# A change to a kernel

A Trainium2 kernel in raw Bass. Each change is traced through the code before it is run; then its result is given, and at the end why.

## The inputs

From the reference program:

~~~python
kernel_name = 'mk_conv_attn_hybrid_d2_conv_nchw512_r2_a7524b'
~~~

The reference program's inputs, by name, type and shape:

~~~text
x: float32 [2, 256, 32, 32]
L0_conv_norm_w: float32 [256]
L0_conv_norm_b: float32 [256]
L0_conv_wq: float32 [256, 256]
L0_conv_bq: float32 [256]
L0_conv_wk: float32 [256, 256]
L0_conv_bk: float32 [256]
L0_conv_wv: float32 [256, 256]
L0_conv_bv: float32 [256]
L0_conv_wp: float32 [256, 256]
L0_conv_bp: float32 [256]
L1_attn_Wq: float32 [256, 256]
L1_attn_bq: float32 [256]
L1_attn_Wk: float32 [256, 256]
L1_attn_bk: float32 [256]
L1_attn_Wv: float32 [256, 256]
L1_attn_bv: float32 [256]
L1_attn_Wo: float32 [256, 256]
L1_attn_bo: float32 [256]
L1_ffn_Wg: float32 [256, 8]
L1_ffn_bg: float32 [8]
L1_ffn_W1: float32 [8, 256, 384]
L1_ffn_b1: float32 [8, 384]
L1_ffn_W2: float32 [8, 384, 256]
L1_ffn_b2: float32 [8, 256]
~~~

## The kernel

This version passes the check below. Parts that the changes do not touch are left out, as marked.

~~~python
from contextlib import ExitStack
import numpy as np
import concourse.bass as bass
from concourse import mybir
ALU = mybir.AluOpType
ACT = mybir.ActivationFunctionType
AX_X = mybir.AxisListType.X
F32 = mybir.dt.float32
F16 = mybir.dt.float16
U32 = mybir.dt.uint32
P = 128
B = 2
C = 256
CC = C // P
N = 1024
NT = N // P
HALF = N // 2
QUARTER = N // 4
HEADS = 8
DK = C // HEADS
TOPK = int(2 * np.log(N))
GROUP = C // 32
E = 8
H = 384
HC = H // P
T = B * N
TT = T // P
TILES = 2 * TT + E - 1
EPS_CONV = 1e-6
EPS_TOK = 1e-5
ATT_SCALE = 1.0 / 16
SPEC_SCALE = 1.0 / 32
ODD, EVEN = 4 * HALF, 2 * QUARTER
TAB = ODD + 2 * EVEN
def split16(a):
    hi = a.astype(np.float16)
    return hi, (a - hi.astype(np.float64)).astype(np.float16)
def dft_constants():
# ... lines 39 to 53 left out
    def forward(parts, length):
        m = np.concatenate(parts, 0).T
        return m.reshape(length // P, P, -1).transpose(1, 0, 2).reshape(P, -1)
    def inverse(parts):
        return np.stack(parts, 1).reshape(P, -1)
    fwd = np.concatenate([forward(o0 + o1, HALF), forward(e, QUARTER), forward(z, QUARTER)], 1)
    inv = np.concatenate([inverse(io0 + io1), inverse(ie), inverse(iz)], 1)
# ... lines 61 to 63 left out
    consts = np.concatenate([
        np.eye(P), (p[:, None] // GROUP == p[None, :] // GROUP) / float(GROUP),
        pair_mask, np.tile(np.arange(E), (P, 1)),
# ... lines 67 to 72 left out
    route[:, 2 * TILES + TT:] = np.tile(np.arange(TT) > 0, E)
    token = P * np.arange(TT)[None, :] + p[:, None]
    const16 = np.concatenate([np.eye(P), p[:, None] < p[None, :], np.ones((P, P)), np.tile(p, (P, 1)), token, token], 1)
    return {
        "const_f16": const16.astype(np.float16), "route_f32": route,
        "const_f32": consts, "inv_f32": inv.astype(np.float32),
# ... lines 79 to 81 left out
def conv_attn_moe_kernel(nc, g, out, debug=None):
    with ExitStack() as ctx:
        def sb(name, shape, dt=F32):
            return ctx.enter_context(nc.sbuf_tensor(name, shape, dt))
        def sem(name):
            return ctx.enter_context(nc.semaphore(name))
        def view(region, at_kb, dims, dt):
            size = int(np.prod(dims)) * (2 if dt == F32 else 1)
            flat = region[:, int(at_kb * 512):int(at_kb * 512) + size]
            if dt == F32:
                flat = flat.bitcast(F32)
            names = "abc"[:len(dims)]
            return flat.rearrange(f"p ({' '.join(names)}) -> p {' '.join(names)}", **dict(zip(names[1:], dims[1:]))) \
                if len(dims) > 1 else flat
        ps = ctx.enter_context(nc.psum_tensor("ps", [P, 8, 512], F32))
# ... lines 97 to 109 left out
        def odd(tab, k):
            return tab[:, 512 * k:512 * (k + 1)]
        def even(tab, which, k):
            o = ODD + which * EVEN + QUARTER * k
            return tab[:, o:o + QUARTER]
        late = sb("late", [P, 12 * 1024], F16)
        wraw = view(late, 0, [8, CC * C], F32)
        def raw(which, chunk):
            return wraw[:, which, chunk * C:(chunk + 1) * C]
        WQ, WK, WV, WP = range(4)
        prep = sb("prep", [P, 3 * 1024 + 256], F16)
        wpT = view(prep, 0, [CC, C], F32)
        A = [view(prep, 2 + i, [CC, C], F16) for i in range(2)]
        UW = [view(prep, 4 + 1.25 * i, [CC, C + 1], F16) for i in range(2)]
        gq = sb("gq", [P, CC])
        ub = [sb(f"ub_{i}", [1, C + 1], F16) for i in "hl"]
        qkvW = [sb(f"qkvW_{i}", [P, CC, 3 * C], F16) for i in "hl"]
        woW = [sb(f"woW_{i}", [P, CC, C], F16) for i in "hl"]
        cols = sb("cols", [P, 5, CC])
        NW, NB, BQ, BK, BV = range(5)
        bp_all = sb("bp_all", [P, C])
        bo_all = sb("bo_all", [P, C])
        qkv_row = sb("qkv_row", [1, 3 * C])
        bg_all = sb("bg_all", [P, E])
        l0 = sb("l0", [P, 24 * 1024], F16)
        x_sb = [view(l0, 24 * b, [CC, N], F32) for b in range(B)]
        h = [[view(l0, 24 * b + 8 + 4 * i, [CC, N], F16) for i in range(2)] for b in range(B)]
        z = [[view(l0, 24 * b + 16 + 4 * i, [CC, N], F16) for i in range(2)] for b in range(B)]
        bn = sb("bn", [P, B * CC, 2, 6])
        mv = sb("mv", [P, B * CC, 2])
        gn = sb("gn", [P, 8, B * CC])
        inv32 = view(l0, 24, [TAB], F32)
        inv = [sb("inv_hi_sb", [P, TAB], F16), sb("inv_lo_sb", [P, TAB], F16)]
        tiles = sb("tiles", [P, 8 * 1024], F16)
        prob = view(tiles, 0, [2, N], F32)
        Pt = [view(tiles, 8 + 4 * i, [2, N], F16) for i in range(2)]
        uT = sb("uT", [P, 2, C + 1])
        u = [sb(f"u_{i}", [P, 2, C], F16) for i in "hl"]
        sm = sb("sm", [P, 5, B * NT])
        t1 = sb("t1", [P, B, NT, C])
        tst = sb("tst", [P, NT, 6])
        tmv = sb("tmv", [P, NT, 2])
        trs = sb("trs", [P, 3, NT])
        work = sb("work", [P, 8 * 1024], F16)
        h32 = view(work, 0, [2, N], F32)
        xn = view(work, 0, [NT, C], F32)
        xf32 = [view(work, 8, [NT, C], F32), view(tiles, 4, [NT, C], F32)]
        ub32 = view(work, 8, [C + 1], F32)[0:1, :]
        xf = [view(work, 4 * i, [NT, C], F16) for i in range(2)]
        xhat = [view(work, 8 + 4 * i, [CC, N], F16) for i in range(2)]
        fold = [view(l0, 16, [4, C], F32), view(tiles, 0, [4, C], F32)]
        prod = [[view(l0, 16 + 4 * i, [4, C], F32) for i in range(2)], [view(work, 4 * i, [4, C], F32) for i in range(2)]]
        prod_pool = [[view(l0, 4 * i, [4, C], F32) for i in range(2)], [view(work, 8 + 4 * i, [4, C], F32) for i in range(2)]]
        qk = sb("qk", [P, NT, 2 * C])
        val = [sb(f"val{b}", [P, NT, C]) for b in range(B)]
        cs = sb("cs", [P, 8, 4 * HEADS])
        spec = sb("spec", [P, 2, 4 * HEADS])
        dspace = [[view(l0, 4 * i, [N], F32) for i in range(4)], [view(tiles, 4 * i, [N], F32) for i in range(4)]]
        even32 = [view(l0, 16, [4, QUARTER], F32), view(work, 0, [4, QUARTER], F32)]
        top = sb("top", [HEADS, 24])
        wT = [sb(f"wT_{i}", [P, NT * HEADS], F16) for i in "hl"]
        by_sum = sb("by_sum", [HEADS, HEADS])
        w32 = cs[:, :, :].rearrange("p a b -> p (a b)")
        wh = sb("wh", [P, 5, 4 * HEADS])
        wh_raw = sb("wh_raw", [P, NT * HEADS])
        Y32 = view(late, 0, [NT, C], F32)
        Y = [view(late, 8 + 4 * i, [NT, C], F16) for i in range(2)]
        cx32 = view(late, 0, [CC, N], F32)
        cx = [view(late, 16 + 4 * i, [CC, N], F16) for i in range(2)]
        yn = qk[:, :, 0:C]
        ehalf = [view(l0, 16, [CC, 3 * QUARTER], F32), view(work, 0, [CC, 3 * QUARTER], F32)]
        RING, FIRST = [], {}
        SPLIT = 3
        def ring(name, n, taker, high=0):
            FIRST.setdefault(name, len(RING))
            RING.extend([(taker, high, name)] * n)
        def step_fills(n):
            ring(f"U{n}", 1, "A")
            if n in (1, 2):
                ring("gn1", 1, "V")
            if 1 <= n <= 4:
                ring(f"attnW{n - 1}", 1, "V", 1)
            if n in (6, 7):
                ring(f"G1_{n - 6}", 2, "V", 1)
            if n in (14, 15):
                ring(f"D0_{n - 14}", 2, "V", 1)
        for args in [("gn0", 1, "V"), ("wpT", 1, "V"), ("gn0", 1, "V"), ("A", 1, "V", 1), ("small", 1, "V"),
                     ("G0_0", 2, "V", 1), ("G0_1", 2, "V", 1), ("UW", 1, "V", 1)]:
            ring(*args)
        for n in range(B * NT):
            step_fills(n)
        PHASE2 = len(RING)
        for args in [("Q0", 2 * NT, "A"), ("D1_0", 2, "V", 1), ("D1_1", 2, "V", 1), ("C0", 2, "V"), ("Q1", 2 * SPLIT, "A"),
# ... lines 203 to 206 left out
        def bank_of(f):
            if f < len(RING0):
                return RING0[f]
            return RING1[f % 2] if f < PHASE2 else RING2[(f - PHASE2) % 8]
        def bank(f):
            return ps[:, bank_of(f), :]
        def taken_count(f):
            return sum(t == RING[f][0] for t, _, _ in RING[:f + 1])
        def high_count(f):
            return sum(hi for _, hi, _ in RING[:f + 1])
        filled, v_taken, a_taken, high_made = sem("filled"), sem("v_taken"), sem("a_taken"), sem("high_made")
        sums_full, sums_taken = sem("sums_full"), sem("sums_taken")
        def fills(name):
            return [f for f, (_, _, n) in enumerate(RING) if n == name]
        def wait_taken(eng, f):
            eng.wait_ge(v_taken if RING[f][0] == "V" else a_taken, taken_count(f))
# ... lines 223 to 234 left out
        yn_ready, t_bo = sem("yn_ready"), sem("t_bo")
        crossed, wh_ready, vi_weighed = sem("crossed"), sem("wh_ready"), sem("vi_weighed")
        v_step = sem("v_step")
        root_ready = sem("root_ready")
        out_sem = sem("out_sem")
        consts_made = sem("consts_made")
        ACTV = nc.scalar.activation
        V, PL, PE = nc.vector, nc.gpsimd, nc.tensor
        xrows = nc.dram_tensor("token_rows_dram", (T, 2 * C), F16).ap()
        yrows = nc.dram_tensor("expert_rows_dram", (2 * T + TILES * P, C), F32).ap()
# ... lines 245 to 247 left out
        ident16, before, all_ones, iota128 = (const16[:, k * P:(k + 1) * P] for k in range(4))
# ... lines 249 to 254 left out
        b1_sb = sb("b1_sb", [P, E, HC])
        b2_all = qk[:, :, C:2 * C]
        stage = [view(prep, 3 * i, [CC * H], F32) for i in range(2)]
        experts = view(l0, 0, [E, 4 * CC * H], F16)
# ... lines 259 to 268 left out
        slot_u = view(work, 5.5, [3, 2 * TT], F32).bitcast(U32)
        onehot_p = view(tiles, 8, [2 * TT, P], F16)
        hot = view(tiles, 5, [2 * TT, TILES], F16)
        onehot_t = view(tiles, 0, [2 * TT, 2 * TILES], F16)
        pf, at_row = view(work, 6, [5, TILES], F32), view(work, 7.75, [3, TILES], F32)
        idx = sb("idx", [P, 2, TILES], U32)
# ... lines 275 to 279 left out
        def out_part(q):
            return outT[:, (q // 4) * CC:(q // 4 + 1) * CC, (q % 4) * 2 * P:(q % 4 + 1) * 2 * P]
        def out_bank(n):
            return ps[:, n, :].rearrange("p (k t) -> p k t", k=CC)
# ... lines 284 to 297 left out
        OUT_PAIRS = ((0, 1), (2, 3), (6,), (4, 5), (7,))
        POOL_PAIRS, TURN_ORDER = (1, 5), (0, 2, 1, 3, 4, 6, 5, 7)
# ... lines 300 to 308 left out
        def _(sp):
            for b in range(B):
                for k in range(CC):
                    sp.dma_start(x_sb[b][:, k, :], g["x"][b].rearrange("(k p) a b -> k p (a b)", p=P)[k]).then_inc(x_in[b * CC + k], 16)
                if b == 0:
                    sp.dma_start(const[:, :], g["const_f32"]).then_inc(const_in, 16)
                    for n, name in enumerate(["L0_conv_norm_w", "L0_conv_norm_b", "L0_conv_bq", "L0_conv_bk", "L0_conv_bv"]):
                        sp.dma_start(cols[:, n, :], g[name].rearrange("(k p) -> p k", p=P), allow_slow_non_contiguous=True).then_inc(small_in, 16)
            for i, name in enumerate(["fwd_hi", "fwd_lo"]):
                sp.dma_start(fwd[i][:, :], g[name]).then_inc(fwd_in, 16)
            for i, name in enumerate(["inv_hi", "inv_lo"]):
                sp.dma_start(inv[i][:, :], g[name]).then_inc(inv_in, 16)
            sp.wait_ge(sums_full, B * NT)
# ... lines 322 to 325 left out
            def stage_load(n):
                if n == 0:
                    sp.wait_ge(filled, FIRST[f"U{B * NT - 1}"] + 1)
                if n >= 2:
                    sp.wait_ge(we_low, n - 1)
                w = g["L1_ffn_W2" if n % 2 else "L1_ffn_W1"][n // 2].rearrange("(k p) h -> p k h", p=P)
                sp.dma_start(stage[n % 2].rearrange("p (k h) -> p k h", k=HC if n % 2 else CC), w).then_inc(stage_in[n % 2], 16)
# ... lines 333 to 356 left out
            for pairs in OUT_PAIRS:
                b, of = pairs[0] // 4, slice(pairs[0] % 4 * 2 * P, (pairs[-1] % 4 + 1) * 2 * P)
                sp.wait_ge(out_taken, 1 + max(TURN_ORDER.index(q) for q in pairs))
                if TURN_ORDER[-1] in pairs:
# ... lines 361 to 364 left out
        def _(pool):
            PL.memset(half_neg[:, :], -0.5).then_inc(consts_made, 1)
            PL.memset(mean_of_all[:, :], 1.0 / C).then_inc(consts_made, 1)
            pool.dma_start(bp_all[:, :], g["L0_conv_bp"].partition_broadcast(P)).then_inc(late_in, 16)
            pool.dma_start(bo_all[:, :], g["L1_attn_bo"].partition_broadcast(P)).then_inc(late_in, 16)
            pool.dma_start(bg_all[:, :], g["L1_ffn_bg"].partition_broadcast(P)).then_inc(late_in, 16)
            for n, name in enumerate(["bq", "bk", "bv"]):
                pool.dma_start(qkv_row[:, n * C:(n + 1) * C], g[f"L1_attn_{name}"].rearrange("(a n) -> a n", a=1)).then_inc(late_in, 16)
            pool.wait_ge(consts_made, 2)
            def group_root(b):
                wait_taken(pool, fills(f"gn{b}")[1])
                PL.tensor_tensor(gn[:, 3, b * CC:(b + 1) * CC], gn[:, 5, b * CC:(b + 1) * CC], half_neg[:, 0:CC], ALU.pow).then_inc(root_ready, 1)
            group_root(0)
            def rstd(n):
                pool.wait_ge(var_ready, n + 1)
                PL.tensor_tensor(trs[:, 1, :], trs[:, 0, :], half_neg[:, :], ALU.pow).then_inc(rstd_ready, 1)
            for n in range(B * NT):
                if n in (4, 5):
                    k = n - 4
                    pool.wait_ge(h1_high, k + 1)
                    PL.tensor_tensor(h[1][1][:, k, :], h32[:, k, :], h[1][0][:, k, :], ALU.subtract).then_inc(h1_low, 1)
                pool.wait_ge(p_high, n + 1)
                if n >= 2:
                    pool.wait_ge(sums_full, n - 1)
                PL.tensor_tensor(Pt[1][:, n % 2, :], prob[:, n % 2, :], Pt[0][:, n % 2, :], ALU.subtract).then_inc(p_low, 1)
                if n == 1:
                    group_root(1)
                if n == 8:
                    rstd(0)
            def expert_low(n):
                pool.wait_ge(we_high, n + 1)
                o = (n % 2) * 2 * CC * H
                PL.tensor_tensor(experts[:, E - 1 - n // 2, o + CC * H:o + 2 * CC * H], stage[n % 2],
                                 experts[:, E - 1 - n // 2, o:o + CC * H], ALU.subtract).then_inc(we_low, 1)
            def rows_low(b):
                pool.wait_ge(row_high, b + 1)
                js = slice(0, NT if b else NT // 2)
                PL.tensor_tensor(yn16[b][:, js, C:2 * C], yn[:, js, :], yn16[b][:, js, 0:C], ALU.subtract).then_inc(row_low, 1)
            def cross_products(b):
                wait_taken(pool, fills(f"Q{b}")[-1])
                for n, (qi, ki) in enumerate([(1, 0), (0, 1)]):
                    PL.tensor_tensor(prod_pool[b][n], qk[:, qi::2, 0:C], qk[:, ki::2, C:2 * C], ALU.mult).then_inc(crossed, 1)
            def weigh_imaginary(b):
                pool.wait_ge(wh_ready, b + 1)
                vi = val[b][:, 1::2, :].rearrange("p a (h d) -> p a h d", d=DK)
                for n, row in enumerate((4, 3)):
                    w = wh[:, row, :].rearrange("p (a h) -> p a h", h=HEADS).unsqueeze(3).to_broadcast([P, 4, HEADS, DK])
                    PL.tensor_tensor(prod_pool[b][n].rearrange("p a (h d) -> p a h d", d=DK), vi, w, ALU.mult).then_inc(vi_weighed, 1)
            def context_low(b):
                pool.wait_ge(cx_high, 3 * b + 1)
                PL.tensor_tensor(cx[1][:, 0, :], cx32[:, 0, :], cx[0][:, 0, :], ALU.subtract).then_inc(cx_low0, 1)
            def residual_bias(b):
                pool.wait_ge(xf32_ready, 2 * b + 2)
                PL.tensor_tensor(t1[:, b, :, :], t1[:, b, :, :], bo_all[:, :].unsqueeze(1).to_broadcast([P, NT, C]), ALU.add).then_inc(t_bo, 1)
            rstd(1)
            cross_products(0)
            residual_bias(0)
            residual_bias(1)
            weigh_imaginary(0)
            cross_products(1)
            for n in range(4):
                expert_low(n)
            context_low(0)
            for n in range(4, 8):
                expert_low(n)
            weigh_imaginary(1)
            for n in range(8, 10):
                expert_low(n)
            rstd(2)
            for n in range(10, 12):
                expert_low(n)
            context_low(1)
            rows_low(0)
            rstd(3)
            for n in range(12, 14):
                expert_low(n)
            rows_low(1)
            pool.wait_ge(hot_ready, 1)
            PL.tensor_tensor(onehot_t[:, :, 0:TILES], hot, token_id.unsqueeze(2).to_broadcast([P, 2 * TT, TILES]), ALU.mult).then_inc(hot_weighed, 1)
            for n in range(14, 2 * E):
                expert_low(n)
            pool.wait_ge(row_out, 16 * B)
            pool.wait_ge(idx_ready, 1)
            for i in range(TILES + 7):
                if i == 7:
                    pool.wait_ge(idx_ready, 2)
                if i < TILES:
                    if i >= 6:
                        pool.wait_ge(x_turned, i - 5)
                    pool.indirect_dma_start(gx[:, i % 6, :], None, xrows, bass.IndirectOffsetOnAxis(idx[:, 0, i:i + 1], 0)).then_inc(gathered[i % 6], 16)
                s = i - 7
                if s >= 0:
                    pool.wait_ge(y_taken, s + 1)
                    pool.indirect_dma_start(yrows, bass.IndirectOffsetOnAxis(idx[:, 1, s:s + 1], 0), ysb[:, s % 4, :], None).then_inc(scattered[s % 4], 16)
            for n, q in enumerate(POOL_PAIRS):
                pool.wait_ge(weighed, n + 1)
                js = slice(2 * q, 2 * q + 2)
                PL.tensor_tensor(ygot[:, 0, js, :], ygot[:, 0, js, :], ygot[:, 1, js, :], ALU.add).then_inc(pool_added, 1)
                pool.wait_ge(pool_added, n + 1)
                PL.tensor_tensor(tt[:, js, :], tt[:, js, :], ygot[:, 0, js, :], ALU.add).then_inc(pool_combined, 1)
        @block.scalar
        def _(act):
            for n, name in enumerate(["wq", "wk", "wv", "wp"]):
                act.dma_start(wraw[:, n, :].rearrange("p (k c) -> p k c", k=CC),
                              g[f"L0_conv_{name}"].rearrange("(k p) c -> p k c", p=P)).then_inc(w_in, 16)
            for n, name in enumerate(["Wq", "Wk", "Wv", "Wo"]):
                act.dma_start(wraw[:, 4 + n, :].rearrange("p (k c) -> p k c", k=CC),
                              g[f"L1_attn_{name}"].rearrange("(k p) c -> p k c", p=P)).then_inc(aw_in, 16)
            def make_high(f, dst, src, **kw):
                act.wait_ge(filled, f + 1)
                ACTV(dst, src, ACT.Identity, **kw).then_inc(high_made, 1)
            def take(f, dst, src, **kw):
                act.wait_ge(filled, f + 1)
                ACTV(dst, src, ACT.Identity, **kw).then_inc(a_taken, 1)
            def attn_weight_high(w):
                f = FIRST[f"attnW{w}"]
                dst = woW[0][:, :, :] if w == 3 else qkvW[0][:, :, w * C:(w + 1) * C]
                make_high(f, dst, bank(f).rearrange("p (k c) -> p k c", k=CC))
            def normalise(b):
                act.wait_ge(affine_ready, b + 1)
                if b:
                    act.wait_ge(h0_low, CC)
                for k in range(CC):
                    q = b * CC + k
                    ACTV(h32[:, k, :], x_sb[b][:, k, :], ACT.Identity, bias=gn[:, 7, q:q + 1],
                         scale=gn[:, 6, q:q + 1]).then_inc(h32_ready, 1)
            def z_high(b, m):
                wait_taken(act, FIRST["small"])
                for half in range(2):
                    f = FIRST[f"G{b}_{m}"] + half
                    make_high(f, z[b][0][:, m, half * 512:(half + 1) * 512], bank(f), bias=gq[:, m:m + 1])
            def x_high(b, m):
                for k in range(2):
                    f = FIRST[f"D{b}_{m}"] + k
                    make_high(f, xhat[0][:, m, k * 512:(k + 1) * 512], bank(f))
            def xf_hi(b):
                for i, part in enumerate((slice(0, 4), slice(4, 8))):
                    act.wait_ge(xf32_ready, 2 * b + i + 1)
                    ACTV(xf[0][:, part, :], xf32[b][:, part, :], ACT.Identity).then_inc(xf_high, 1)
            def take_qkv(b, chunks=range(NT)):
                for k in range(2 * chunks[0], 2 * chunks[-1] + 2):
                    f = fills(f"Q{b}")[k]
                    if k == 0 and b:
                        act.wait_ge(spec_ready, b)
                    dst = qk[:, k // 2, :] if k % 2 == 0 else val[b][:, k // 2, :]
                    take(f, dst, bank(f)[:, 0:512 if k % 2 == 0 else 256])
            def delays(b):
                act.wait_ge(peak_ready, b + 1)
                ACTV(dspace[b][2][0:HEADS, :], dspace[b][0][0:HEADS, :], ACT.Exp, bias=top[:, 16:17], scale=1.0 / (N * DK)).then_inc(exp_ready, 1)
            def y_hi(b):
                for i in range(2):
                    act.wait_ge(y_ready, 2 * b + i + 1)
                    ACTV(Y[0][:, i::2, :], Y32[:, i::2, :], ACT.Identity).then_inc(y_high, 1)
            def cx_hi(b):
                wait_taken(act, FIRST[f"I{b}"] + 1)
                ACTV(cx[0][:, 0, :], cx32[:, 0, :], ACT.Identity).then_inc(cx_high, 1)
                for i, half in enumerate((slice(0, HALF), slice(HALF, N))):
                    if i == 0:
                        act.wait_ge(cx_half, b + 1)
                    else:
                        wait_taken(act, FIRST[f"I{b}"] + 3)
                    ACTV(cx[0][:, 1, half], cx32[:, 1, half], ACT.Identity).then_inc(cx_high, 1)
            def expert_high(n):
                act.wait_ge(stage_in[n % 2], 16 * (n // 2 + 1))
# ... lines 529 to 534 left out
                if n == 12:
                    wait_taken(act, fills("gate0")[1])
                o = (n % 2) * 2 * CC * H
                ACTV(experts[:, E - 1 - n // 2, o:o + CC * H], stage[n % 2], ACT.Identity).then_inc(we_high, 1)
# ... lines 539 to 548 left out
            def turned_tokens(b, parts=range(4)):
                for k in parts:
                    f = fills(f"YT{b}")[k]
                    take(f, tT[b][:, :, k * 2 * P:(k + 1) * 2 * P], bank(f).rearrange("p (k t) -> p k t", k=CC))
# ... lines 553 to 633 left out
            def weigh(q):
                for c in range(2):
                    act.wait_ge(y_in[c][q], 16)
                    for j in (2 * q, 2 * q + 1):
                        last = ACTV(ygot[:, c, j, :], ygot[:, c, j, :], ACT.Identity, scale=gt[:, 2 + c, j:j + 1])
                last.then_inc(weighed, 1)
# ... lines 640 to 648 left out
        def _(dve):
            steps = [0]
            def step(ins):
                steps[0] += 1
                ins.then_inc(v_step, 1)
                dve.wait_ge(v_step, steps[0])
            def full(f):
                dve.wait_ge(filled, f + 1)
            def low(f, dst, src, hi, scalar=1.0, op0=ALU.mult):
                full(f)
                dve.wait_ge(high_made, high_count(f))
                V.scalar_tensor_tensor(out=dst, in0=src, scalar=scalar, in1=hi, op0=op0, op1=ALU.subtract).then_inc(v_taken, 1)
# ... lines 661 to 663 left out
            def channel_stats(b):
                for q in range(b * CC, (b + 1) * CC):
                    dve.wait_ge(x_in[q], 16)
                    for s in range(2):
                        last = V.bn_stats(bn[:, q, s, :], x_sb[b][:, q % CC, s * 512:(s + 1) * 512])
                    step(last)
                    last = V.bn_aggr(mv[:, q, :], bn[:, q, :, :].rearrange("p a b -> p (a b)"))
                last.then_inc(mean_ready, 1)
            def group_mean(b):
                q = slice(b * CC, (b + 1) * CC)
                f = fills(f"gn{b}")[0]
                full(f)
                V.tensor_copy(gn[:, 1, q], bank(f)[:, 0:CC]).then_inc(v_taken, 1)
                wait_taken(dve, f)
                step(V.tensor_tensor(gn[:, 2, q], mv[:, q, 0], gn[:, 1, q], ALU.subtract))
                step(V.tensor_tensor(gn[:, 4, q], gn[:, 2, q], gn[:, 2, q], ALU.mult))
                V.tensor_tensor(gn[:, 4, q], gn[:, 4, q], mv[:, q, 1], ALU.add).then_inc(spread_ready, 1)
            def group_affine(b):
                q = slice(b * CC, (b + 1) * CC)
                f = fills(f"gn{b}")[1]
                full(f)
                V.tensor_scalar(gn[:, 5, q], bank(f)[:, 0:CC], EPS_CONV, None, ALU.add).then_inc(v_taken, 1)
# ... lines 686 to 713 left out
            def attn_weight_low(w):
                f = FIRST[f"attnW{w}"]
                dst = [woW[i][:, :, :] if w == 3 else qkvW[i][:, :, w * C:(w + 1) * C] for i in range(2)]
                low(f, dst[1], bank(f).rearrange("p (k c) -> p k c", k=CC), dst[0])
            def z_low(b, m):
                for half in range(2):
                    f = FIRST[f"G{b}_{m}"] + half
                    s = slice(half * 512, (half + 1) * 512)
                    low(f, z[b][1][:, m, s], bank(f), z[b][0][:, m, s], scalar=gq[:, m:m + 1], op0=ALU.add)
            def score_max(n):
                wait_taken(dve, FIRST[f"U{n}"])
                dve.wait_ge(s_full, n + 1)
                r = uT[:, n % 2, C:C + 1]
                step(V.reduce_max(sm[:, 0, n:n + 1], psS, AX_X))
                step(V.tensor_tensor(sm[:, 1, n:n + 1], sm[:, 0, n:n + 1], r, ALU.add))
                V.tensor_tensor(sm[:, 2, n:n + 1], r, sm[:, 1, n:n + 1], ALU.subtract).then_inc(bias_ready, 1)
            def weigh_values(n):
                dve.wait_ge(s_exp, n + 1)
                step(V.reciprocal(sm[:, 4, n:n + 1], sm[:, 3, n:n + 1]))
                if n >= 2:
                    dve.wait_ge(sums_full, n - 1)
                step(V.tensor_scalar(u[0][:, n % 2, :], uT[:, n % 2, 0:C], sm[:, 4, n:n + 1], None, ALU.mult))
                V.scalar_tensor_tensor(out=u[1][:, n % 2, :], in0=uT[:, n % 2, 0:C], scalar=sm[:, 4, n:n + 1],
                                       in1=u[0][:, n % 2, :], op0=ALU.mult, op1=ALU.subtract).then_inc(u_ready, 1)
            def take_tokens(b):
                dve.wait_ge(sums_full, NT * (b + 1))
                for j in range(0, NT, 2):
                    V.tensor_tensor(t1[:, b, j:j + 2, :], psV[:, j:j + 2, :],
                                    bp_all[:, :].unsqueeze(1).to_broadcast([P, 2, C]), ALU.add).then_inc(sums_taken, 1)
                dve.wait_ge(sums_taken, (NT // 2) * (b + 1))
            def token_stats(b, done=0):
                for j in range(done, NT):
                    last = V.bn_stats(tst[:, j, :], t1[:, b, j, :])
                step(last)
                for j in range(NT):
                    last = V.bn_aggr(tmv[:, j, :], tst[:, j, :])
                step(last)
                V.tensor_scalar(trs[:, 0, :], tmv[:, :, 1], EPS_TOK, None, ALU.add).then_inc(var_ready, 1)
            def token_norm(b):
                dve.wait_ge(rstd_ready, b + 1)
                for j in range(NT):
                    last = V.tensor_scalar(xn[:, j, :], t1[:, b, j, :], tmv[:, j, 0:1], trs[:, 1, j:j + 1],
                                           ALU.subtract, ALU.mult)
                step(last)
            def token_shift(b):
                dve.wait_ge(rstd_ready, B + b + 1)
                V.scalar_tensor_tensor(out=trs[:, 2, :], in0=tmv[:, :, 0], scalar=-1.0, in1=trs[:, 1, :],
                                       op0=ALU.mult, op1=ALU.mult).then_inc(shift_ready, 1)
            def fold_tokens(b):
                x32 = xf32[b]
                V.tensor_tensor(x32[:, 0:4, :], xn[:, 0:4, :], xn[:, 4:8, :], ALU.subtract)
                V.tensor_tensor(fold[b], xn[:, 0:4, :], xn[:, 4:8, :], ALU.add).then_inc(xf32_ready, 1)
                dve.wait_ge(xf32_ready, 2 * b + 1)
                V.tensor_tensor(x32[:, 4:6, :], fold[b][:, 0:2, :], fold[b][:, 2:4, :], ALU.subtract)
                V.tensor_tensor(x32[:, 6:8, :], fold[b][:, 0:2, :], fold[b][:, 2:4, :], ALU.add).then_inc(xf32_ready, 1)
            def xf_low(b):
                for i, part in enumerate((slice(0, 4), slice(4, 8))):
                    dve.wait_ge(xf_high, 2 * b + i + 1)
                    V.tensor_tensor(xf[1][:, part, :], xf32[b][:, part, :], xf[0][:, part, :], ALU.subtract).then_inc(xf_ready, 1)
            def x_low(b, m):
                for k in range(2):
                    f = FIRST[f"D{b}_{m}"] + k
                    s = slice(k * 512, (k + 1) * 512)
                    low(f, xhat[1][:, m, s], bank(f), xhat[0][:, m, s])
            def cross_spectrum(b):
                wait_taken(dve, fills(f"Q{b}")[-1])
                for n, (qi, ki) in enumerate([(0, 0), (1, 1)]):
                    pr = prod[b][n]
                    step(V.tensor_tensor(pr, qk[:, qi::2, 0:C], qk[:, ki::2, C:2 * C], ALU.mult))
                    V.tensor_reduce(cs[:, n, :], pr.rearrange("p a (h d) -> p (a h) d", d=DK), AX_X, ALU.add)
                for n in range(2):
                    dve.wait_ge(crossed, 2 * b + n + 1)
                    last = V.tensor_reduce(cs[:, 2 + n, :], prod_pool[b][n].rearrange("p a (h d) -> p (a h) d", d=DK), AX_X, ALU.add)
                step(last)
                rr, ii, ir, ri = (cs[:, n, :] for n in range(4))
                step(V.tensor_tensor(cs[:, 4, :], pair_mask, ii, ALU.mult))
                V.tensor_tensor(spec[:, 0, :], rr, cs[:, 4, :], ALU.add)
                V.tensor_tensor(cs[:, 5, :], ii, cs[:, 4, :], ALU.subtract)
                step(V.tensor_tensor(cs[:, 6, :], ir, ri, ALU.subtract))
                step(V.tensor_tensor(cs[:, 7, :], pair_mask, cs[:, 6, :], ALU.mult))
                V.tensor_tensor(spec[:, 1, :], cs[:, 7, :], cs[:, 5, :], ALU.add).then_inc(spec_ready, 1)
            def delays(b):
                hs = slice(0, HEADS)
                corr, left, weight = (t[hs, :] for t in dspace[b][0:3])
                fe, fo = FIRST[f"C{b}"], FIRST[f"C{b}"] + 1
                ev, ep = even32[b][hs, 0:2, :], even32[b][hs, 2:4, :]
                full(fe)
                step(V.tensor_copy(ev[:, 0, :], bank(fe)[hs, QUARTER:512]))
                V.tensor_tensor(ep[:, 0, :], ev[:, 0, :], bank(fe)[hs, 0:QUARTER], ALU.add)
                V.tensor_tensor(ep[:, 1, :], ev[:, 0, :], bank(fe)[hs, 0:QUARTER], ALU.subtract).then_inc(v_taken, 1)
                wait_taken(dve, fe)
                full(fo)
                V.tensor_tensor(corr[:, 0:HALF], ep.rearrange("p a b -> p (a b)"), bank(fo)[hs, :], ALU.add)
                V.tensor_tensor(corr[:, HALF:N], ep.rearrange("p a b -> p (a b)"), bank(fo)[hs, :], ALU.subtract).then_inc(v_taken, 1)
                wait_taken(dve, fo)
                step(V.max(top[:, 0:8], corr))
                V.tensor_scalar(top[:, 16:17], top[:, 0:1], -1.0 / (N * DK), None, ALU.mult).then_inc(peak_ready, 1)
                step(V.match_replace(left, top[:, 0:8], corr, -3.0e38))
                step(V.max(top[:, 8:16], left))
                dve.wait_ge(exp_ready, b + 1)
                step(V.scalar_tensor_tensor(out=left, in0=corr, scalar=top[:, TOPK - 1:TOPK], in1=weight, op0=ALU.is_ge, op1=ALU.mult,
                                            accum_out=top[:, 17:18]))
                step(V.reciprocal(top[:, 18:19], top[:, 17:18]))
                V.tensor_scalar(by_sum[:, :], ident[hs, hs], top[:, 18:19], None, ALU.mult).then_inc(weight_ready, 1)
            def w_fold(b):
                f = FIRST[f"T{b}"]
                full(f)
                w = w32[:, 0:NT * HEADS]
                step(V.tensor_copy(w, bank(f)[:, 0:NT * HEADS]))
                q = NT * HEADS // 4
                fd, sums = w32[:, 4 * q:8 * q], w32[:, 8 * q:10 * q]
                V.tensor_tensor(fd[:, 0:2 * q], w[:, 0:2 * q], w[:, 2 * q:4 * q], ALU.subtract)
                step(V.tensor_tensor(sums, w[:, 0:2 * q], w[:, 2 * q:4 * q], ALU.add))
                V.tensor_tensor(fd[:, 2 * q:3 * q], sums[:, 0:q], sums[:, q:2 * q], ALU.subtract)
                step(V.tensor_tensor(fd[:, 3 * q:4 * q], sums[:, 0:q], sums[:, q:2 * q], ALU.add))
                step(V.tensor_copy(wT[0][:, :], fd))
                V.tensor_tensor(wT[1][:, :], fd, wT[0][:, :], ALU.subtract).then_inc(v_taken, 1)
            def apply_delays(b):
                f = FIRST[f"W{b}"]
                full(f)
                V.tensor_scalar(wh_raw[:, :], bank(f)[:, 0:NT * HEADS], SPEC_SCALE, None, ALU.mult).then_inc(v_taken, 1)
                wait_taken(dve, f)
                pairs = wh_raw[:, :].rearrange("p (a i h) -> p a i h", i=2, h=HEADS)
                m = pair_mask.rearrange("p (a h) -> p a h", h=HEADS)
                w = [wh[:, n, :].rearrange("p (a h) -> p a h", h=HEADS) for n in range(4)]
                V.tensor_tensor(w[2], m, pairs[:, :, 0, :], ALU.mult)
                step(V.tensor_tensor(w[0], m, pairs[:, :, 1, :], ALU.mult))
                step(V.tensor_tensor(w[1], pairs[:, :, 1, :], w[0], ALU.subtract))
                step(V.tensor_tensor(w[3], w[2], w[1], ALU.add))
                def wide(ap):
                    return ap.unsqueeze(3).to_broadcast([P, 4, HEADS, DK])
                def heads(ap):
                    return ap.rearrange("p a (h d) -> p a h d", d=DK)
                vr = heads(val[b][:, 0::2, :])
                yr, yi = heads(Y32[:, 0::2, :]), heads(Y32[:, 1::2, :])
                pr = [heads(p) for p in prod[b]]
                V.tensor_copy(wh[:, 4, :].rearrange("p (a h) -> p a h", h=HEADS), w[0]).then_inc(wh_ready, 1)
                V.tensor_tensor(pr[0], vr, wide(pairs[:, :, 0, :]), ALU.mult)
                dve.wait_ge(vi_weighed, 2 * b + 1)
                step(V.tensor_tensor(pr[1], vr, wide(w[0]), ALU.mult))
                V.tensor_tensor(yr, pr[0], heads(prod_pool[b][0]), ALU.subtract).then_inc(y_ready, 1)
                dve.wait_ge(vi_weighed, 2 * b + 2)
                V.tensor_tensor(yi, pr[1], heads(prod_pool[b][1]), ALU.add).then_inc(y_ready, 1)
                for i in range(2):
                    dve.wait_ge(y_high, 2 * b + i + 1)
                    V.tensor_tensor(Y[1][:, i::2, :], Y32[:, i::2, :], Y[0][:, i::2, :], ALU.subtract).then_inc(y_low, 1)
            def inverse(b):
                for m in range(CC):
                    fe = FIRST[f"I{b}"] + 2 * m
                    fo = fe + 1
                    full(fe)
                    step(V.tensor_copy(ehalf[b][:, m, 0:QUARTER], bank(fe)[:, QUARTER:512]))
                    e0 = ehalf[b][:, m, 0:QUARTER]
                    V.tensor_tensor(ehalf[b][:, m, QUARTER:HALF], e0, bank(fe)[:, 0:QUARTER], ALU.add)
                    V.tensor_tensor(ehalf[b][:, m, HALF:HALF + QUARTER], e0, bank(fe)[:, 0:QUARTER], ALU.subtract).then_inc(v_taken, 1)
                    wait_taken(dve, fe)
                    full(fo)
                    ee = ehalf[b][:, m, QUARTER:HALF + QUARTER]
                    first = V.tensor_tensor(cx32[:, m, 0:HALF], ee, bank(fo), ALU.add)
                    if m == 1:
                        first.then_inc(cx_half, 1)
                    V.tensor_tensor(cx32[:, m, HALF:N], ee, bank(fo), ALU.subtract).then_inc(v_taken, 1)
                for i, half in enumerate((slice(0, HALF), slice(HALF, N))):
                    dve.wait_ge(cx_high, 3 * b + 2 + i)
                    V.tensor_tensor(cx[1][:, 1, half], cx32[:, 1, half], cx[0][:, 1, half], ALU.subtract).then_inc(cx_low1, 1)
            def add_attention(b, stats=False):
                dve.wait_ge(t_bo, b + 1)
                for j in range(NT):
                    f = fills(f"O{b}")[j]
                    full(f)
                    V.scalar_tensor_tensor(out=t1[:, b, j, :], in0=bank(f)[:, 0:C], scalar=1.0 / (N * SPEC_SCALE),
                                           in1=t1[:, b, j, :], op0=ALU.mult, op1=ALU.add).then_inc(v_taken, 1)
                    if stats and j:
                        wait_taken(dve, fills(f"O{b}")[j - 1])
                        V.bn_stats(tst[:, j - 1, :], t1[:, b, j - 1, :])
                wait_taken(dve, f)
            def gate_take(b):
                for half, f in enumerate(fills(f"gate{b}")):
                    full(f)
                    js = slice(b * NT + half * NT // 2, b * NT + (half + 1) * NT // 2)
                    V.tensor_tensor(sc[:, js, :], bank(f)[:, 0:NT // 2 * E].rearrange("p (j e) -> p j e", e=E),
                                    trs[:, 1, half * NT // 2:(half + 1) * NT // 2].unsqueeze(2).to_broadcast([P, NT // 2, E]), ALU.mult).then_inc(v_taken, 1)
                    wait_taken(dve, f)
            def gate_order(b):
                js = slice(b * NT, (b + 1) * NT)
                step(V.tensor_tensor(sc[:, js, :], sc[:, js, :], bg_all[:, :].unsqueeze(1).to_broadcast([P, NT, E]), ALU.add))
                for j in range(b * NT, (b + 1) * NT):
# ... lines 901 to 905 left out
            def by_tile(ap):
                return ap.rearrange("p (j e) -> p j e", e=E)
            def by_expert(ap):
                return ap.rearrange("p (e j) -> p e j", e=E)
            def route():
# ... lines 911 to 935 left out
                wait_taken(dve, f)
                step(V.tensor_reduce(slot[:, 0, :], oh32.rearrange("p c (j e) -> p (c j) e", e=E), AX_X, ALU.add))
                step(V.tensor_copy(slot_u[:, 0, :], slot[:, 0, :]))
                V.tensor_scalar(slot_u[:, 1, :], slot_u[:, 0, :], P - 1, None, ALU.bitwise_and)
# ... lines 940 to 953 left out
                step(V.tensor_tensor(after, iota_tile[0:1, :].unsqueeze(2).to_broadcast([1, TILES, E]),
                                     cum[0:1, 1, :].unsqueeze(1).to_broadcast([1, TILES, E]), ALU.is_ge))
                step(V.tensor_reduce(at_row[0:1, 0, :], after, AX_X, ALU.add))
                step(V.tensor_scalar(at_row[0:1, 1, :], at_row[0:1, 0, :], -1.0, float(E - 1), ALU.mult, ALU.add))
                step(V.tensor_scalar(at_row[0:1, 2, :], at_row[0:1, 1, :], 0.0, None, ALU.max))
# ... lines 959 to 969 left out
            def take_gathered(s):
                dve.wait_ge(x_turned, s + 1)
                if s >= 2:
                    dve.wait_ge(hid_full, s - 1)
                V.tensor_copy(xT[:, s % 2, :], psx[s % 2]).then_inc(x_taken, 1)
            def hidden_low(s):
                dve.wait_ge(hid_high, s + 1)
                if s >= 3:
                    dve.wait_ge(y_full, s - 2)
                V.tensor_tensor(hh[1][:, s % 3, :], hf[:, s % 3, :], hh[0][:, s % 3, :], ALU.subtract).then_inc(hid_low, 1)
            def take_result(s):
                e = dve.value_load(where[0:1, s:s + 1], min_val=0, max_val=E - 1)
                dve.wait_ge(y_full, s + 1)
                if s >= 4:
                    dve.wait_ge(scattered[s % 4], 16 * (s // 4))
                V.tensor_tensor(ysb[:, s % 4, :], psy[s % 2], b2_all[:, bass.ds(e, 1), :].rearrange("p a c -> p (a c)"), ALU.add).then_inc(y_taken, 1)
# ... lines 986 to 1006 left out
                if n < B * NT:
                    score_max(n)
                if n == 0:
                    channel_stats(1)
                if n == 1:
                    group_mean(1)
                if n == 2:
                    group_affine(1)
                if 1 <= n <= 4:
                    attn_weight_low(n - 1)
                if n in (6, 7):
                    z_low(1, n - 6)
                if n == NT:
                    dve.wait_ge(late_in, 16 * 6)
                    take_tokens(0)
                if n == 9:
                    token_stats(0)
                if n == 10:
                    token_norm(0)
                if n == 11:
                    fold_tokens(0)
                if n == 12:
                    xf_low(0)
                if n in (14, 15):
                    x_low(0, n - 14)
            take_tokens(1)
            token_stats(1)
            token_norm(1)
            fold_tokens(1)
            xf_low(1)
            cross_spectrum(0)
            x_low(1, 0)
            x_low(1, 1)
            delays(0)
            f = FIRST["wgm"]
            full(f)
            V.tensor_tensor(wg_sb[:, :, :], wg_sb[:, :, :], bank(f)[:, 0:E].unsqueeze(1).to_broadcast([P, CC, E]), ALU.subtract).then_inc(v_taken, 1)
            w_fold(0)
            apply_delays(0)
            cross_spectrum(1)
            inverse(0)
            delays(1)
            add_attention(0)
            for j in range(0, 2):
                V.bn_stats(tst[:, j, :], t1[:, 0, j, :])
            w_fold(1)
            for j in range(2, 6):
                V.bn_stats(tst[:, j, :], t1[:, 0, j, :])
            apply_delays(1)
            token_stats(0, 6)
            token_shift(0)
            gate_take(0)
            inverse(1)
            gate_order(0)
            add_attention(1, stats=True)
            dve.wait_ge(yn_ready, 1)
            token_stats(1, NT - 1)
            dve.wait_ge(row_high, 1)
            V.tensor_tensor(yn16[0][:, NT // 2:, C:2 * C], yn[:, NT // 2:, :], yn16[0][:, NT // 2:, 0:C], ALU.subtract).then_inc(row_low_v, 1)
            token_shift(1)
            gate_take(1)
            gate_order(1)
            route()
            dve.wait_ge(b2_in, 16 * E)
            for i in range(TILES + 3):
                if i < TILES:
                    take_gathered(i)
                if 0 <= i - 2 < TILES:
                    hidden_low(i - 2)
                if 0 <= i - 3 < TILES:
                    take_result(i - 3)
            combine()
        @block.tensor
        def _(pe):
            at = [0]
            def fill(name):
                f = at[0]
                at[0] += 1
                assert RING[f][2] == name
                if f < len(RING0):
                    if RING0[f] in RING0[:f]:
                        wait_taken(pe, f - 2)
                elif f < len(RING0) + 2:
                    wait_taken(pe, f - 3)
                elif f < PHASE2:
                    wait_taken(pe, f - 2)
# ... lines 1093 to 1098 left out
                else:
                    wait_taken(pe, f - 8)
                return bank(f)
            def product(dst, parts, more=()):
                seq = []
                for (lh, ll), (rh, rl) in parts:
                    seq += [(lh, rh), (lh, rl), (ll, rh)]
                seq += list(more)
                for n, (lhs, rhs) in enumerate(seq):
                    last = PE.matmul(dst, lhs, rhs, start=(n == 0), stop=(n == len(seq) - 1))
                return last
            def hl(pair, *ix):
                return tuple(t[ix] for t in pair)
            S = slice(None)
            def group_means(b):
                pe.wait_ge(mean_ready, b + 1)
                PE.matmul(fill(f"gn{b}")[:, 0:CC], blockdiag, mv[:, b * CC:(b + 1) * CC, 0], start=True, stop=True).then_inc(filled, 1)
            def group_spreads(b):
                pe.wait_ge(spread_ready, b + 1)
                PE.matmul(fill(f"gn{b}")[:, 0:CC], blockdiag, gn[:, 4, b * CC:(b + 1) * CC], start=True, stop=True).then_inc(filled, 1)
            def attn_weight(w):
                if w == 0:
                    pe.wait_ge(aw_in, 64)
                dst = fill(f"attnW{w}")
                for m in range(CC):
                    for o in range(CC):
                        last = PE.transpose(dst[:, m * C + o * P:m * C + (o + 1) * P], raw(4 + w, o)[:, m * P:(m + 1) * P], ident)
                last.then_inc(filled, 1)
# ... lines 1127 to 1152 left out
            def project_queries(b, m):
                pe.wait_ge(h1_low if b else h0_low, CC)
                if b == 0:
                    wait_taken(pe, FIRST["A"])
                for half in range(2):
                    s = slice(half * 512, (half + 1) * 512)
                    product(fill(f"G{b}_{m}"), [(hl(A, S, k, slice(m * P, (m + 1) * P)), hl(h[b], S, k, s)) for k in range(CC)]).then_inc(filled, 1)
            def project_values(n):
                b, i = n // NT, n % NT
                pe.wait_ge(rows_ready, 2)
                if n == 0:
                    wait_taken(pe, FIRST["UW"])
                product(fill(f"U{n}")[:, 0:C + 1], [(hl(h[b], S, k, slice(i * P, (i + 1) * P)), hl(UW, S, k, S)) for k in range(CC)],
                        [(ones[:, :], t[:, :]) for t in ub]).then_inc(filled, 1)
            def scores(n):
# ... lines 1168 to 1205 left out
            def project(b, chunks=range(NT)):
                pe.wait_ge(late_in, 16 * 6)
                wait_taken(pe, FIRST[f"D{b}_1"] + 1)
                for j in chunks:
                    for lo, n in ((0, 512), (512, 256)):
                        more = [(dc_row[:, :], qkv_row[:, lo:lo + n])] if j == 6 else []
                        product(fill(f"Q{b}")[:, 0:n], [(hl(xhat, S, k, slice(j * P, (j + 1) * P)), hl(qkvW, S, k, slice(lo, lo + n))) for k in range(CC)],
                                more).then_inc(filled, 1)
# ... lines 1214 to 1216 left out
                def sp_(chunk):
                    return spec[:, chunk % 2, (chunk // 2) * HEADS:(chunk // 2 + 1) * HEADS]
# ... lines 1219 to 1245 left out
            def inverse(b):
                pe.wait_ge(inv_in, 32)
                pe.wait_ge(y_low, 2 * b + 2)
                for m in range(CC):
                    cs_ = slice(m * P, (m + 1) * P)
                    dst = fill(f"I{b}")
                    for which in range(2):
                        last = product(dst[:, which * QUARTER:(which + 1) * QUARTER],
                                       [(hl(Y, S, 4 + 2 * which + k, cs_), tuple(even(t, which, k) for t in inv)) for k in range(2)])
                    last.then_inc(filled, 1)
                    product(fill(f"I{b}"), [(hl(Y, S, k, cs_), tuple(odd(t, k) for t in inv)) for k in range(4)]).then_inc(filled, 1)
            def out_project(b, chunks=range(NT)):
                pe.wait_ge(cx_low0, b + 1)
                for j in chunks:
                    if j in (0, NT // 2):
                        pe.wait_ge(cx_low1, 2 * b + 1 + 2 * j // NT)
                    product(fill(f"O{b}")[:, 0:C], [(hl(cx, S, k, slice(j * P, (j + 1) * P)), hl(woW, S, k, S)) for k in range(CC)]).then_inc(filled, 1)
            def turn_tokens(b, k):
                wait_taken(pe, fills(f"O{b}")[2 * k + 1])
                dst = fill(f"YT{b}")
                for m in range(CC):
                    for a in range(2):
                        last = PE.transpose(dst[:, m * 2 * P + a * P:m * 2 * P + (a + 1) * P], t1[:, b, 2 * k + a, m * P:(m + 1) * P], ident)
                last.then_inc(filled, 1)
            def gate(b, half):
                wait_taken(pe, FIRST["wgm"])
                wait_taken(pe, fills(f"YT{b}")[2 * half + 1])
                dst = fill(f"gate{b}")
                for j in range(NT // 2):
# ... lines 1275 to 1279 left out
            def turn_gathered(s):
                pe.wait_ge(gathered[s % 6], 16 * (s // 6 + 1))
                if s >= 2:
                    pe.wait_ge(x_taken, s - 1)
                for k in range(4):
                    last = PE.matmul(psx[s % 2][:, k * P:(k + 1) * P], gx[:, s % 6, k * P:(k + 1) * P], ident16, start=True, stop=True)
                last.then_inc(x_turned, 1)
# ... lines 1287 to 1312 left out
            def read_where(i):
                n = min(8, TILES - i)
                _, at_expert[i % 16:i % 16 + n] = nc.values_load_multi_w_load_instructions(
                    where[0:1, i:i + n], engines=(mybir.EngineType.PE,), min_val=0, max_val=E - 1,
                    skip_runtime_bounds_check_because="VectorE holds them between 0 and E - 1")
# ... lines 1318 to 1414 left out
_INS = ['x', 'L0_conv_norm_w', 'L0_conv_norm_b', 'L0_conv_wq', 'L0_conv_bq', 'L0_conv_wk', 'L0_conv_bk',
# ... lines 1416 to 1418 left out
def kernel(**inputs):
# ... lines 1420 to 1426 left out
    for name, a in {**given, **dft_constants()}.items():
        arrays[f"in_{name}_dram"] = a
        tensors[name] = nc.dram_tensor(f"in_{name}_dram", a.shape, _mybir.dt.from_np(a.dtype), kind="ExternalInput").ap()
    out = nc.dram_tensor("out_0_dram", (B, C, 32, 32), _mybir.dt.float32, kind="ExternalOutput").ap()
# ... lines 1431 to 1434 left out
~~~

## The check

Each version is built for the chip and then run in the instruction-level simulator with its race detector on. The run must end, and the outputs must be finite and agree with the reference within bounds. A version can fail by a data race, a semaphore race, a deadlock, NaN or inf, wrong values, a read of memory that it has not written, or a refusal by the build. The simulator fills memory that was never written with NaN and refuses most reads of bytes that still belong to an earlier tile. The race detector takes semaphore waits and drains, with what follows from them, as order. Queue order serves between TensorE's matmuls and transposes, except in the row-tile case below; on another engine it does not order a compute instruction's write after an earlier compute instruction's read, whatever the distance. It also counts as data races, when nothing orders them, two engines on one PSUM bank and 32-partition quadrant, reads included; two matmuls from different row tiles of one tiling mode into one bank and quadrant; and two Pool instructions in which different Q7 cores both read or both write the same 16 partitions, the cores being counted from each operand's start partition. A wait on an engine's compute instruction covers its earlier compute instructions. Most reads of SBUF or PSUM bytes last written under another tensor's name are refused, padding included.

## Change 1, to the kernel above

~~~diff
--- before.py
+++ after.py
@@ -160,6 +160,7 @@
         fold = [view(l0, 16, [4, C], F32), view(tiles, 0, [4, C], F32)]
         prod = [[view(l0, 16 + 4 * i, [4, C], F32) for i in range(2)], [view(work, 4 * i, [4, C], F32) for i in range(2)]]
         prod_pool = [[view(l0, 4 * i, [4, C], F32) for i in range(2)], [view(work, 8 + 4 * i, [4, C], F32) for i in range(2)]]
+        cross_pool = [prod_pool[0], [view(tiles, 4 * i, [4, C], F32) for i in range(2)]]
         qk = sb("qk", [P, NT, 2 * C])
         val = [sb(f"val{b}", [P, NT, C]) for b in range(B)]
         cs = sb("cs", [P, 8, 4 * HEADS])
@@ -401,9 +402,11 @@
                 js = slice(0, NT if b else NT // 2)
                 PL.tensor_tensor(yn16[b][:, js, C:2 * C], yn[:, js, :], yn16[b][:, js, 0:C], ALU.subtract).then_inc(row_low, 1)
             def cross_products(b):
-                wait_taken(pool, fills(f"Q{b}")[-1])
-                for n, (qi, ki) in enumerate([(1, 0), (0, 1)]):
-                    PL.tensor_tensor(prod_pool[b][n], qk[:, qi::2, 0:C], qk[:, ki::2, C:2 * C], ALU.mult).then_inc(crossed, 1)
+                for half in range(2):
+                    wait_taken(pool, fills(f"Q{b}")[NT * (half + 1) - 1])
+                    a = slice(2 * half, 2 * half + 2)
+                    for n, (qi, ki) in enumerate([(1, 0), (0, 1)]):
+                        PL.tensor_tensor(cross_pool[b][n][:, a, :], qk[:, qi::2, 0:C][:, a, :], qk[:, ki::2, C:2 * C][:, a, :], ALU.mult).then_inc(crossed, 1)
             def weigh_imaginary(b):
                 pool.wait_ge(wh_ready, b + 1)
                 vi = val[b][:, 1::2, :].rearrange("p a (h d) -> p a h d", d=DK)
@@ -775,15 +778,19 @@
                     f = FIRST[f"D{b}_{m}"] + k
                     s = slice(k * 512, (k + 1) * 512)
                     low(f, xhat[1][:, m, s], bank(f), xhat[0][:, m, s])
-            def cross_spectrum(b):
-                wait_taken(dve, fills(f"Q{b}")[-1])
-                for n, (qi, ki) in enumerate([(0, 0), (1, 1)]):
-                    pr = prod[b][n]
-                    step(V.tensor_tensor(pr, qk[:, qi::2, 0:C], qk[:, ki::2, C:2 * C], ALU.mult))
-                    V.tensor_reduce(cs[:, n, :], pr.rearrange("p a (h d) -> p (a h) d", d=DK), AX_X, ALU.add)
-                for n in range(2):
-                    dve.wait_ge(crossed, 2 * b + n + 1)
-                    last = V.tensor_reduce(cs[:, 2 + n, :], prod_pool[b][n].rearrange("p a (h d) -> p (a h) d", d=DK), AX_X, ALU.add)
+            def cross_spectrum(b, halves=range(2)):
+                for half in halves:
+                    wait_taken(dve, fills(f"Q{b}")[NT * (half + 1) - 1])
+                    a, ah = slice(2 * half, 2 * half + 2), slice(2 * half * HEADS, (2 * half + 2) * HEADS)
+                    for n, (qi, ki) in enumerate([(0, 0), (1, 1)]):
+                        pr = prod[b][n][:, a, :]
+                        step(V.tensor_tensor(pr, qk[:, qi::2, 0:C][:, a, :], qk[:, ki::2, C:2 * C][:, a, :], ALU.mult))
+                        V.tensor_reduce(cs[:, n, ah], pr.rearrange("p a (h d) -> p (a h) d", d=DK), AX_X, ALU.add)
+                    for n in range(2):
+                        dve.wait_ge(crossed, 4 * b + 2 * half + n + 1)
+                        last = V.tensor_reduce(cs[:, 2 + n, ah], cross_pool[b][n][:, a, :].rearrange("p a (h d) -> p (a h) d", d=DK), AX_X, ALU.add)
+                if half == 0:
+                    return
                 step(last)
                 rr, ii, ir, ri = (cs[:, n, :] for n in range(4))
                 step(V.tensor_tensor(cs[:, 4, :], pair_mask, ii, ALU.mult))
@@ -1043,14 +1050,13 @@
             V.tensor_tensor(wg_sb[:, :, :], wg_sb[:, :, :], bank(f)[:, 0:E].unsqueeze(1).to_broadcast([P, CC, E]), ALU.subtract).then_inc(v_taken, 1)
             w_fold(0)
             apply_delays(0)
-            cross_spectrum(1)
+            cross_spectrum(1, range(1))
+            cross_spectrum(1, range(1, 2))
             inverse(0)
             delays(1)
             add_attention(0)
-            for j in range(0, 2):
-                V.bn_stats(tst[:, j, :], t1[:, 0, j, :])
             w_fold(1)
-            for j in range(2, 6):
+            for j in range(0, 6):
                 V.bn_stats(tst[:, j, :], t1[:, 0, j, :])
             apply_delays(1)
             token_stats(0, 6)
~~~

### Trace

1. The hunks in order:
   - A new list `cross_pool`. Entry 0 is `prod_pool[0]` (l0, 0-4 and 4-8 KB); entry 1 is two 4 KB views of `tiles`, at 0-4 and 4-8 KB.
   - Pool `cross_products` goes from two multiplies per batch to four, in halves. It waits for Q fills 7 and 15 and adds 4 to `crossed` per batch.
   - VectorE `cross_spectrum` takes `halves`. It touches `prod[b]`, `cs` rows 0-3 in column halves, and the waits `4*b + 2*half + n + 1`; it returns early after half 0.
   - The call order: `cross_spectrum(1)` becomes two adjacent calls, and the `bn_stats` of tokens 0 and 1 move behind `w_fold(1)`.

2. Indices. `take_qkv` writes `qk[:, k // 2, :]` at even k and `val` at odd k. `fills(f"Q{b}")[NT * (half + 1) - 1]` is 7, then 15. Fill 7 is k=7, so chunks 0-3 are in `qk` by then. `qk[:, 1::2, 0:C]` names chunks 1,3,5,7. With `a`=0:2 that is 1,3, and the key side `0::2` gives 0,2, so half 0 stays in chunks 0-3. Half 1 uses 5,7 and 4,6, covered by fill 15. Q1 lies in the ring in pieces (first `2*SPLIT`=6), so fill 7 falls in a later piece. `fills` collects by name and `taken_count` counts A entries up to it, so the wait still names that fill.

3. Shapes. `prod[b][n][:, a, :]` is [128,2,256], and both `qk` operands match it. The reduce input becomes [128,16,32]; strides 256 = 8*32 let `(a h)` merge. The output `cs[:, n, ah]` has columns 0:16, then 16:32. Together they fill 32 columns, the same values as before. All operands are fp32 SBUF starting at partition 0, legal for both engines, and each Pool core stays on its own 16 partitions.

4. `crossed` values. Pool raises it to 1,2 (b=0 half 0), 3,4 (half 1), 5,6,7,8 (b=1). VectorE waits 1,2,3,4, then 4+0+0+1=5,6 and 4+2+0+1=7,8. Each wait names the multiply that wrote the slice it reads, and one engine makes all increments. No printed line elsewhere waits on `crossed`; some omitted lines cannot be checked for one.

5. Does Pool overwrite live bytes of `tiles` for b=1? Other views there are `prob` (0-8), `Pt` (8-16), `fold[1]` (0-4), `xf32[1]` (4-12) and `dspace[1]` (0-16).
   - `prob` and `Pt` belong to the 16 attention steps. `take_tokens(1)` waits `sums_full` 16, and `fold_tokens(1)` already reuses those bytes.
   - `fold[1]` and `xf32[1]` are read by VectorE in `fold_tokens(1)` and `xf_low(1)`, and by ScalarE in `xf_hi(1)`. `xf_low(1)` waits `xf_high` and raises `xf_ready`.
   - VectorE's `x_low(1, ...)` comes after `xf_low(1)`, and `project` waits for the D1_1 taking before filling Q1. ScalarE takes the fills and Pool waits for fill 7. That chain orders both readers before the Pool write.

6. `dspace[1]` comes next on the same bytes: `corr` at 0-4, `left` at 4-8, `weight` at 8-12. `delays(1)` writes `corr` after `cross_spectrum(1, range(1, 2))`. Does the first call's missing `step(last)` leave its reduces unfinished? The second call's `step` instructions wait on VectorE instructions later in the queue, and a wait on an engine's compute instruction covers its earlier compute instructions, so half 0's reads are covered. Half 1's are covered by its own `step(last)`. Pool's writes are ordered through `crossed` 8. ScalarE's `weight` write waits `peak_ready` and touches 8-12 only.

7. Could half-0 work start while PE still reads `xhat`? `xhat` sits at work 8-16 and PE reads it until Q1 fill 15. The old target `prod_pool[1]` is those bytes; the new target is `tiles`, clear of it. VectorE's `prod[1]` is work 0-8, which held `xn` and `xf`. PE reads `xf` for D1, before D1_1 is taken and so before Q1. `weigh_imaginary(1)` still writes work 8-16, but Pool has by then waited for Q1 fill 15 in half 1, so PE's reads are complete.

8. For b=0, Pool now writes l0 0-8 after Q0 fill 7. Those bytes held `x_sb[0]`, whose readers on VectorE and ScalarE, `channel_stats(0)` and `normalise(0)`, feed the projections before any U fill. `h[0]` at 8-16 is not touched. `prod[0]` at l0 16-24 held `z[0]` and `fold[0]`. The scores of steps 0-7 were finished before `sums_full` 16, which VectorE awaited in `take_tokens(1)`, and `fold_tokens(0)` precedes it with waits between. Nothing printed needs l0 0-8 or 16-24 between fills 7 and 15.

9. Reuse of `cross_pool[0]`: `delays(0)` writes l0 0-8 after `step(last)`. `weigh_imaginary(0)` writes it after `wh_ready` 1, which VectorE raises after `crossed` 4 and the delays. Both reuses are ordered.

10. Overwriting `qk` by batch 1: `take_qkv(1)` waits `spec_ready` 1. VectorE raises it after its own reads with `step(last)` and after `crossed` 4, so Pool's four reads of batch 0 are included. The later overwriting of `qk` by `yn` and `b2_all` has guards in omitted lines and cannot be checked; batch 1's `spec_ready` still follows all eight multiplies.

11. Inside `cross_spectrum`: does a multiply overwrite a product still being reduced? The slot for n=1 is another buffer, and half 1 writes rows 2:4 while half 0 used 0:2. `cs` columns are disjoint too. Each reduce of VectorE's own product reads it after a `step`. The final reads of `rr, ii, ir, ri` follow `step(last)`, and queued halves before it are covered. With `range(2)` or `range(1, 2)`, `half` ends at 1 and the tail runs once; with `range(1)` the return skips it. `cs` also serves `w_fold(0)`, whose last read precedes steps in `apply_delays(0)`.

12. Moved `bn_stats`. No wait was removed. `add_attention(0)` ends with `wait_taken(dve, f)`, so `t1[:, 0]` is complete. `tst` entries 0 and 1 are written after `w_fold(1)`, and their previous readers in `token_stats(1)` were closed by `step(last)`. `token_stats(0, 6)` adds 6 and 7, then steps. `w_fold(1)` rewrites `cs`, whose last reader was batch 1's spectrum; the steps in `inverse(0)` cover it.

13. Deadlock. Pool's order is unchanged: `weigh_imaginary(0)` before `cross_products(1)`. VectorE calls `apply_delays(0)` before either batch 1 call, so `wh_ready` 1 needs nothing from them. The two batch 1 calls are adjacent, so VectorE needs Q1 fill 15 at the same place as before, and the new waits are for earlier fills. No new cycle appears.

14. Weighing. The riskiest new access is Pool's write of `tiles` 0-8 KB while Q1 is still being projected. The chain through `wait_taken(pe, FIRST[f"D{b}_1"] + 1)` and the Q1 fill 7 wait closes its past, and `step(last)` with `crossed` 8 closes its future. The remaining doubt is an omitted line waiting on `crossed` or using `tiles`. The forecast is that the version passes.

Verdict before the run: it passes the check (chance of passing: 88 in 100).

### Result

The version passed the check.

## Why change 1 passed

A near version failed with a data race:

~~~text
RaceCondition: Single-core race (core 0)
WRITE(work) without proper synchronization with prior op READ(work) which is PE instruction #1167, but this WRITE is only synchronized with PE instructions through #1160.
Prior Instruction I-5701 :  PE Matmult wait:S[a_taken]>=37 out=[dt.float32@ps_set:[[4096, 128], [1, 256]]] in=[dt.float16@qkvW_h_set+512:[[1536, 128], [1, 256]], dt.float16@work_set+4608:[[8192, 128], [1, 128]]] start_tensor_calc=True stop_tensor_calc=False tile_size=(128, 128) tile_position=(0, 0) 
[cut]
~~~

From that version to this one:

~~~diff
--- before.py
+++ after.py
@@ -161,4 +161,5 @@
         prod = [[view(l0, 16 + 4 * i, [4, C], F32) for i in range(2)], [view(work, 4 * i, [4, C], F32) for i in range(2)]]
         prod_pool = [[view(l0, 4 * i, [4, C], F32) for i in range(2)], [view(work, 8 + 4 * i, [4, C], F32) for i in range(2)]]
+        cross_pool = [prod_pool[0], [view(tiles, 4 * i, [4, C], F32) for i in range(2)]]
         qk = sb("qk", [P, NT, 2 * C])
         val = [sb(f"val{b}", [P, NT, C]) for b in range(B)]
@@ -406,5 +407,5 @@
                     a = slice(2 * half, 2 * half + 2)
                     for n, (qi, ki) in enumerate([(1, 0), (0, 1)]):
-                        PL.tensor_tensor(prod_pool[b][n][:, a, :], qk[:, qi::2, 0:C][:, a, :], qk[:, ki::2, C:2 * C][:, a, :], ALU.mult).then_inc(crossed, 1)
+                        PL.tensor_tensor(cross_pool[b][n][:, a, :], qk[:, qi::2, 0:C][:, a, :], qk[:, ki::2, C:2 * C][:, a, :], ALU.mult).then_inc(crossed, 1)
             def weigh_imaginary(b):
                 pool.wait_ge(wh_ready, b + 1)
@@ -788,5 +789,5 @@
                     for n in range(2):
                         dve.wait_ge(crossed, 4 * b + 2 * half + n + 1)
-                        last = V.tensor_reduce(cs[:, 2 + n, ah], prod_pool[b][n][:, a, :].rearrange("p a (h d) -> p (a h) d", d=DK), AX_X, ALU.add)
+                        last = V.tensor_reduce(cs[:, 2 + n, ah], cross_pool[b][n][:, a, :].rearrange("p a (h d) -> p (a h) d", d=DK), AX_X, ALU.add)
                 if half == 0:
                     return
~~~

The riskiest point is the earlier start of batch 1's Pool products. `wait_taken(pool, fills(f"Q{b}")[NT * (half + 1) - 1])` releases half 0 after Q1 fill 7, while TensorE still has fills 8 to 15 to make from `xhat`, at 8-16 KB of `work`.

The near version wrote those products to `prod_pool[1]`, the same 8-16 KB. Its message names a read at `work_set+4608` with weights at `qkvW_h_set+512`. `xhat[0]` starts at element 4096, so this is chunk 4 with `lo` 512, Q1 fill 9. The write was ordered only through PE #1160, not #1167. The writing instruction is cut, but the only write that the second diff moves is Pool's multiply in `cross_products`; its half 0 of `prod_pool[1][0]` covers elements 4096 to 5119, which include the read.

Here `cross_pool` sends batch 1 to `tiles`, 0-8 KB, which those matmuls do not read. The last earlier readers there, `xf_hi(1)` and `xf_low(1)`, come before VectorE takes D1_1, and `project` waits for that taking before Q1. `weigh_imaginary(1)` still writes `prod_pool[1]`, but after Pool's half 1 wait on fill 15. `delays(1)` reuses `tiles` after `crossed` 8 and `step(last)`.

The deciding rule is in the check's text: accesses by two engines to the same bytes, at least one of them a write, need waits or drains, or what follows from them, to order them. The code shows which wait is too early.

On a chip. No chip run of this version is shown, and a pass in the simulator leaves that open.

The trace in hindsight. The forecast was right. Step 7 decided it: it put the old target on `xhat` and the new one clear of it, which is the near version's race. Steps 5, 6 and 9 closed the past and future of the new buffers. One statement of step 5 is false. Step 5 says "Other views there are" and lists five names; `onehot_t` (from 0 KB), `hot` (from 5 KB) and `onehot_p` (from 8 KB) are views of `tiles` too. They are harmless, since `route()` follows `delays(1)` on VectorE. Steps 4 and 10 left doubts on unprinted lines about `crossed` and `qk`; the pass shows no fault there in the simulator.

To carry over. When a consumer is split so that it starts after part of a producer's fills, check whether its output buffer overlaps the inputs that the remaining fills still read, since the old full wait may have protected them.
